# A change to a kernel

A Trainium2 kernel in Tile for eight cores. Each change is traced through the code before it is run; then its result is given, and at the end why.

## The inputs

From the reference program:

~~~python
kernel_name = 'mk_xattn_ffn_d1_seqx_r8_694b48'
~~~

The reference program's inputs, by name, type and shape, before any split over the cores:

~~~text
x: bfloat16 [8, 256, 128]
ctx_2048: bfloat16 [8, 512, 256]
L0_xattn_w_qkv: bfloat16 [384, 128]
L0_xattn_w_proj: bfloat16 [128, 128]
L0_xattn_b_proj: bfloat16 [128]
L0_ffn_conf_w: bfloat16 [8, 128]
L0_ffn_conf_b: bfloat16 [8]
L0_ffn_gate_w: bfloat16 [8, 512, 128]
L0_ffn_up_w: bfloat16 [8, 512, 128]
L0_ffn_down_w: bfloat16 [8, 128, 512]
L0_ffn_wealth: bfloat16 [8]
~~~

## The kernel

This version passes the check below.

~~~python
from concourse import bass, mybir
from concourse.masks import make_identity
F32 = mybir.dt.float32
BF = mybir.dt.bfloat16
ACT = mybir.ActivationFunctionType
ALU = mybir.AluOpType
AX = mybir.AxisListType
ENG = mybir.EngineType
SAFE = 60.0
GROUPS = [list(range(8))]
def input_shard_spec():
    d = ("core_a", "core_b", "hbm")
    return {
        "x": (d, None, None),
        "ctx_2048": (d, None, None),
        "L0_ffn_gate_w": (d, None, None),
        "L0_ffn_up_w": (d, None, None),
        "L0_ffn_down_w": (d, None, None),
    }
def kernel(tc, ins, outs):
    nc = tc.nc
    out = outs[0]
    x, ctx = ins["x"], ins["ctx_2048"]
    NI = 2
    with (
        tc.sbuf_pool(name="const", bufs=1) as cp,
        tc.sbuf_pool(name="work", bufs=3) as wp,
        tc.sbuf_pool(name="pexp", bufs=9) as pp,
        tc.psum_pool(name="psS", bufs=3) as psS,
        tc.psum_pool(name="psA", bufs=2) as psA,
    ):
        x_sb = cp.tile([128, 2, 128], BF, name="x_sb")
        wq_sb = cp.tile([128, 3, 128], BF, name="wq_sb")
        ctx_sb = cp.tile([128, 4, 256], BF, name="ctx_sb")
        nc.sync.dma_start(out=x_sb[:, 0, :], in_=x[0, 0:128, :])
        nc.sync.dma_start(out=wq_sb[:], in_=ins["L0_xattn_w_qkv"][:, :].rearrange("(t p) c -> p t c", p=128))
        nc.sync.dma_start(out=ctx_sb[:], in_=ctx[0].rearrange("(t p) c -> p t c", p=128))
        nc.sync.dma_start(out=x_sb[:, 1, :], in_=x[0, 128:256, :])
        gw_sb = cp.tile([128, 4, 128], BF, name="gw_sb")
        uw_sb = cp.tile([128, 4, 128], BF, name="uw_sb")
        dw_sb = cp.tile([128, 512], BF, name="dw_sb")
        nc.sync.dma_start(out=gw_sb[:], in_=ins["L0_ffn_gate_w"][0].rearrange("(t p) c -> p t c", p=128))
        nc.sync.dma_start(out=uw_sb[:], in_=ins["L0_ffn_up_w"][0].rearrange("(t p) c -> p t c", p=128))
        nc.sync.dma_start(out=dw_sb[:], in_=ins["L0_ffn_down_w"][0])
        wp_sb = cp.tile([128, 128], BF, name="wp_sb")
        nc.sync.dma_start(out=wp_sb[:], in_=ins["L0_xattn_w_proj"][:, :])
        cw_sb = cp.tile([8, 128], BF, name="cw_sb")
        nc.sync.dma_start(out=cw_sb[:], in_=ins["L0_ffn_conf_w"][:, :])
        bp_sb = cp.tile([128, 128], BF, name="bp_sb")
        nc.sync.dma_start(out=bp_sb[:], in_=ins["L0_xattn_b_proj"][:].partition_broadcast(128))
        cb_sb = cp.tile([1, 8], BF, name="cb_sb")
        nc.sync.dma_start(out=cb_sb[:], in_=ins["L0_ffn_conf_b"][:].unsqueeze(0))
        we_sb = cp.tile([128, 8], BF, name="we_sb")
        nc.sync.dma_start(out=we_sb[:], in_=ins["L0_ffn_wealth"][:].partition_broadcast(128))
        with tc.manual_schedule(engines={ENG.PE, ENG.Activation, ENG.DVE, ENG.Pool}):
            ident = cp.tile([128, 128], BF, name="ident")
            msk = cp.tile([128, 16], BF, name="msk")
            warm = cp.tile([128, 512], BF, name="warm")
            epst = cp.tile([128, 1], F32, name="epst")
            ones1 = cp.tile([1, 128], BF, name="ones1")
            hwe = cp.tile([128, 8], F32, name="hwe")
            neghalf = cp.tile([128, 1], F32, name="neghalf")
            vx = cp.tile([128, 6, 16, 9], BF, name="vx")
            iota8 = cp.tile([128, 8], F32, name="iota8")
            okt = cp.tile([16, 2], BF, name="okt")
            aT_fb = cp.tile([128, 256], BF, name="aT_fb")
            nc.vector.memset(warm[:], 0.0)
            nc.vector.memset(epst[:], 1e-5)
            wqm = cp.tile([128, 544], BF, name="wqm")
            nc.vector.memset(wqm[:], 0.0)
            qfull = cp.tile([128, 2, 16, 128], BF, name="qfull")
            nc.vector.memset(qfull[:, 0], 0.0)
            make_identity(nc, ident[:])
            nc.gpsimd.memset(msk[:], 1.0)
            nc.gpsimd.affine_select(out=msk[:], in_=msk[:], pattern=[[-8, 16]], base=0, channel_multiplier=1, compare_op=ALU.is_ge, fill=0.0)
            nc.gpsimd.affine_select(out=msk[:], in_=msk[:], pattern=[[8, 16]], base=7, channel_multiplier=-1, compare_op=ALU.is_ge, fill=0.0)
            nc.gpsimd.memset(neghalf[:], -0.5)
            nc.gpsimd.memset(ones1[:], 1.0)
            nc.gpsimd.memset(vx[:, :, :, 8:9], 1.0)
            nc.gpsimd.iota(iota8[:], pattern=[[1, 8]], base=0, channel_multiplier=0, allow_small_or_imprecise_dtypes=True)
            def ln_first(src):
                st = wp.tile([128, 6], F32, name="st")
                nc.vector.bn_stats(out=st[:], in_=src)
                return st
            def ln_second(st, act=False):
                mv = wp.tile([128, 2], F32, name="mv")
                rs = wp.tile([128, 1], F32, name="rs")
                nc.vector.bn_aggr(out=mv[:], in_=st[:])
                if act:
                    nc.scalar.activation(out=rs[:], in_=mv[:, 1:2], func=ACT.Sqrt, bias=epst[:])
                    nc.vector.reciprocal(out=rs[:], in_=rs[:])
                else:
                    nc.vector.tensor_scalar(out=mv[:, 1:2], in0=mv[:, 1:2], scalar1=1e-5, scalar2=None, op0=ALU.add)
                    nc.gpsimd.tensor_tensor(out=rs[:], in0=mv[:, 1:2], in1=neghalf[:], op=ALU.pow)
                return mv, rs
            def ln_apply(src, dst, mv, rs):
                nc.vector.tensor_scalar(out=dst, in0=src, scalar1=mv[:, 0:1], scalar2=rs[:], op0=ALU.subtract, op1=ALU.mult)
            xn = cp.tile([128, 2, 128], BF, name="xn")
            wqT = cp.tile([128, 3, 128], BF, name="wqT")
            kT = cp.tile([128, 768], BF, name="kT")
            xnT = cp.tile([128, 256], BF, name="xnT")
            qT = cp.tile([128, 256], BF, name="qT")
            qblk = cp.tile([128, 2, 4, 128], BF, name="qblk")
            def warm_up(n):
                ps = psS.tile([128, 2, 512], F32, name="wps", tag="s")
                for i in range(n):
                    nc.tensor.matmul(ps[:, 0, :], warm[:, 0:128], warm[:], start=True, stop=True)
            def xn_transpose(t):
                ps = psA.tile([128, 128], BF, name="pst", tag="a")
                nc.tensor.transpose(ps[:], xn[:, t, :], ident[:])
                nc.vector.tensor_copy(out=xnT[:, t * 128:(t + 1) * 128], in_=ps[:])
            def q_block(t, ps, fills):
                for j in range(4):
                    nc.tensor.matmul(ps(j), wqm[:, j * 128:(j + 1) * 128], xnT[:, t * 128:(t + 1) * 128], start=True, stop=True)
                fills()
            def q_spread(t):
                for hq in range(4):
                    r = slice(hq * 32, hq * 32 + 32)
                    nc.vector.tensor_copy(out=qfull[r, t, hq * 4:hq * 4 + 4, :], in_=qblk[r, t])
            warm_up(6)
            mv0, rs0 = ln_second(ln_first(x_sb[:, 0, :]), True)
            nc.scalar.preload_act_table_set("exp_and_others")
            ps = psS.tile([128, 3, 128], BF, name="pst", tag="s")
            psk = psS.tile([128, 4, 128], BF, name="pst", tag="s")
            for t in range(3):
                nc.tensor.transpose(ps[:, t, :], wq_sb[:, t, :], ident[:])
            for t in range(2):
                nc.tensor.transpose(psk[:, t, :], ctx_sb[:, t, 0:128], ident[:])
            ln_apply(x_sb[:, 0, :], xn[:, 0, :], mv0, rs0)
            nc.vector.tensor_copy(
                out=wqm[:].rearrange("p (j x) -> p j x", x=136)[:, :, 0:128].rearrange("p j (a b) -> p j a b", b=32)[:, :, :, 0:8],
                in_=ps[:, 0, :].rearrange("p (a j d) -> p j a d", j=4, d=8))
            st1 = ln_first(x_sb[:, 1, :])
            xn_transpose(0)
            for t in range(2, 4):
                nc.tensor.transpose(psk[:, t, :], ctx_sb[:, t, 0:128], ident[:])
            nc.scalar.copy(out=kT[:, 0:512], in_=psk[:].rearrange("p a b -> p (a b)"))
            mv1, rs1 = ln_second(st1)
            nc.vector.tensor_copy(out=wqT[:], in_=ps[:])
            psq = [psA.tile([128, 512], F32, name="psq", tag="a") for _ in range(2)]
            def q_fill0():
                for b, e in ((0, nc.vector.tensor_copy), (1, nc.scalar.copy)):
                    e(out=qblk[:, 0, 2 * b:2 * b + 2, :], in_=psq[b][:, 0:256].rearrange("p (j c) -> p j c", c=128))
            q_block(0, lambda j: psq[j // 2][:, (j % 2) * 128:(j % 2) * 128 + 128], q_fill0)
            ln_apply(x_sb[:, 1, :], xn[:, 1, :], mv1, rs1)
            q_spread(0)
            nc.gpsimd.memset(okt[:, 1:2], 1.0)
            nc.gpsimd.memset(qfull[:, 1], 0.0)
            nc.gpsimd.memset(aT_fb[:], 0.0)
            nc.gpsimd.tensor_copy(out=vx[:, 0:4, :, 0:8], in_=ctx_sb[:, :, 128:256].rearrange("p t (h d) -> p t h d", d=8))
            SC = 8 ** -0.5
            x1 = cp.tile([128, 2, 128], F32, name="x1")
            x2 = cp.tile([128, 2, 128], BF, name="x2")
            x2T = cp.tile([128, 256], BF, name="x2T")
            comb = cp.tile([128, 2, 8], F32, name="comb")
            xb = cp.tile([128, 2, 128], F32, name="xb")
            ob = cp.tile([128, 2, 128], BF, name="ob")
            wT = [cp.tile([128, 4, 128], BF, name=f"wT{j}") for j in range(3)]
            wall = [cp.tile([128, 8, 4, 128], BF, name=f"wall{j}") for j in range(3)]
            wpT = cp.tile([128, 128], BF, name="wpT")
            cwT = cp.tile([128, 8], BF, name="cwT")
            sps, pes = {}, {}
            def s_mm(g):
                t, j = divmod(g, 12)
                sps[g] = sp = psS.tile([128, 2, 512], F32, name="sp", tag="s")
                for b in range(2):
                    kt, hq = divmod(2 * j + b, 4)
                    if g < 2:
                        r = slice(hq * 32, hq * 32 + 32)
                        nc.tensor.matmul(sp[:, b, :], kT[r, kt * 128:(kt + 1) * 128], qblk[r, t, :, :].rearrange("p a b -> p (a b)"), start=True, stop=True)
                    else:
                        nc.tensor.matmul(sp[:, b, :], kT[:, kt * 128:(kt + 1) * 128],
                                         qfull[:, t, hq * 4:hq * 4 + 4, :].rearrange("p a b -> p (a b)"), start=True, stop=True)
            def s_exp(g):
                sp = sps.pop(g)
                pes[g] = pe = pp.tile([128, 2, 4, 128], BF, name="pe", tag="pe")
                nc.scalar.activation(out=pe[:].rearrange("p a b c -> p a (b c)"), in_=sp[:], func=ACT.Exp, scale=SC)
            def pv_unit(o, pe, j):
                for b in range(2):
                    u = 2 * j + b
                    kt, hq = u // 4, u % 4
                    for hh in range(4):
                        h = hq * 4 + hh
                        nc.tensor.matmul(o[:, h, :], pe[:, b, hh, :], vx[:, kt, h, :],
                                         start=(u == 0 and hh == 0), stop=(kt == 5), skip_group_check=True)
            def self_x():
                xn_transpose(1)
            def self_kq():
                qk = psA.tile([128, 2, 256], F32, name="qk", tag="a")
                nc.tensor.matmul(qk[:, 0, :], wqT[:, 1, :], xnT[:], start=True, stop=True)
                nc.tensor.matmul(qk[:, 1, :], wqT[:, 0, :], xnT[:], start=True, stop=True)
                nc.vector.tensor_copy(out=kT[:, 512:768], in_=qk[:, 0, :])
                nc.vector.tensor_copy(out=qT[:], in_=qk[:, 1, :])
            def self_q1():
                psq = psA.tile([128, 4, 128], F32, name="psq", tag="a")
                q_block(1, lambda j: psq[:, j, :], lambda: nc.vector.tensor_copy(out=qblk[:, 1], in_=psq[:]))
            def self_v():
                vs = psA.tile([128, 2, 128], F32, name="vs", tag="a")
                for t in range(2):
                    nc.tensor.matmul(vs[:, t, :], xnT[:, t * 128:(t + 1) * 128], wqT[:, 2, :], start=True, stop=True)
                nc.vector.tensor_copy(out=vx[:, 4:6, :, 0:8], in_=vs[:].rearrange("p t (h d) -> p t h d", d=8))
            def wtrans(j):
                srcw = (gw_sb, uw_sb, dw_sb)[j]
                ps = psA.tile([128, 4, 128], BF, name="pst", tag="a")
                for t in range(4):
                    s = srcw[:, t, :] if j < 2 else srcw[:, t * 128:(t + 1) * 128]
                    nc.tensor.transpose(ps[:, t, :], s, ident[:])
                nc.vector.tensor_copy(out=wT[j][:], in_=ps[:])
            def wgather():
                with tc.collective(replica_groups=GROUPS, shared_outs=[w[:] for w in wall], sems=3) as cc:
                    for j in range(3):
                        cc.remote_dma_broadcast_einops(
                            wall[j][:].rearrange("p r a b -> p r (a b)"), wT[j][:].rearrange("p a b -> p (a b)"), remote_sem=cc.sems[j], repeat="R p f -> S p R f")
                    for j in range(3):
                        cc.wait_inc(cc.sems[j], 16, acquire=[wall[j][:]])
            def small_trans():
                ps = psA.tile([128, 2, 128], BF, name="pst", tag="a")
                nc.tensor.transpose(ps[:, 0, :], wp_sb[:], ident[:])
                nc.tensor.transpose(ps[:, 1, 0:8], cw_sb[:], ident[0:8, 0:8])
                nc.vector.tensor_copy(out=wpT[:], in_=ps[:, 0, :])
                nc.vector.tensor_copy(out=cwT[:], in_=ps[:, 1, 0:8])
                nc.gpsimd.tensor_scalar(out=hwe[:], in0=we_sb[:], scalar1=0.5, scalar2=None, op0=ALU.mult)
                for t in range(2):
                    nc.gpsimd.tensor_tensor(out=xb[:, t, :], in0=x_sb[:, t, :], in1=bp_sb[:], op=ALU.add)
            def chain(t, o):
                S = {}
                def d0():
                    rd = wp.tile([128, 16], F32, name="rd")
                    nc.vector.reciprocal(out=rd[:], in_=o[:, :, 8])
                    S["a"] = a = wp.tile([128, 16, 8], BF, name="a")
                    nc.vector.tensor_tensor(out=a[:], in0=o[:, :, 0:8], in1=rd[:].unsqueeze(2).to_broadcast([128, 16, 8]), op=ALU.mult)
                def p1():
                    ps = psA.tile([128, 128], BF, name="pst", tag="a")
                    nc.tensor.transpose(ps[:], S["a"][:].rearrange("p h d -> p (h d)"), ident[:])
                    S["aT"] = aT = wp.tile([128, 128], BF, name="aT")
                    nc.vector.tensor_copy(out=aT[:], in_=ps[:])
                def p2a():
                    pj = psA.tile([128, 128], F32, name="pj", tag="a")
                    nc.tensor.matmul(pj[:], aT_fb[:, t * 128:(t + 1) * 128], wpT[:], start=True, stop=False)
                    nc.tensor.matmul(pj[:], S["aT"][:], wpT[:], start=False, stop=True)
                    nc.vector.tensor_tensor(out=x1[:, t, :], in0=pj[:], in1=xb[:, t, :], op=ALU.add)
                def p2b():
                    S["mv"], S["rs"] = ln_second(ln_first(x1[:, t, :]))
                def p2c():
                    ln_apply(x1[:, t, :], x2[:, t, :], S["mv"], S["rs"])
                def p3():
                    ps = psA.tile([128, 128], BF, name="pst", tag="a")
                    nc.tensor.transpose(ps[:], x2[:, t, :], ident[:])
                    nc.vector.tensor_copy(out=x2T[:, t * 128:(t + 1) * 128], in_=ps[:])
                def p4():
                    S["lg"] = lg = psA.tile([128, 8], F32, name="lg", tag="a")
                    nc.tensor.matmul(lg[:], ones1[:], cb_sb[:], start=True, stop=False)
                    nc.tensor.matmul(lg[:], x2T[:, t * 128:(t + 1) * 128], cwT[:], start=False, stop=True)
                def p5():
                    S["z"] = z = wp.tile([128, 8], F32, name="z")
                    nc.scalar.activation(out=z[:], in_=S["lg"][:], func=ACT.Tanh, scale=0.5)
                def p6a():
                    z = S["z"]
                    nc.vector.scalar_tensor_tensor(out=z[:], in0=z[:], scalar=1.0, in1=hwe[:], op0=ALU.add, op1=ALU.mult)
                    S["m8"] = m8 = wp.tile([128, 8], F32, name="m8")
                    nc.vector.max(out=m8[:], in_=z[:])
                def p6b():
                    z, m8 = S["z"], S["m8"]
                    S["dl"] = dl = wp.tile([128, 1], F32, name="dl")
                    nc.vector.tensor_tensor(out=dl[:], in0=m8[:, 0:1], in1=m8[:, 1:2], op=ALU.subtract)
                    i8 = wp.tile([128, 8], mybir.dt.uint32, name="i8")
                    nc.vector.max_index(i8[:], m8[:], z[:])
                    idf = wp.tile([128, 2], F32, name="idf")
                    nc.gpsimd.tensor_copy(out=idf[:], in_=i8[:, 0:2])
                    hot = [wp.tile([128, 8], F32, name=f"hot{i}") for i in range(2)]
                    for i in range(2):
                        nc.gpsimd.tensor_scalar(out=hot[i][:], in0=iota8[:], scalar1=idf[:, i:i + 1], scalar2=0.5, op0=ALU.is_equal, op1=ALU.mult)
                    S["sum"] = sm = wp.tile([128, 8], F32, name="sm")
                    S["dif"] = df = wp.tile([128, 8], F32, name="df")
                    nc.gpsimd.tensor_tensor(out=df[:], in0=hot[0][:], in1=hot[1][:], op=ALU.subtract)
                    nc.gpsimd.tensor_tensor(out=sm[:], in0=hot[0][:], in1=hot[1][:], op=ALU.add)
                def p7a():
                    nc.scalar.activation(out=S["dl"][:], in_=S["dl"][:], func=ACT.Tanh, scale=0.5)
                def p7b():
                    nc.vector.scalar_tensor_tensor(out=comb[:, t, :], in0=S["dif"][:], scalar=S["dl"][:], in1=S["sum"][:], op0=ALU.mult, op1=ALU.add)
                return dict(d0=d0, p1=p1, p2a=p2a, p2b=p2b, p2c=p2c, p3=p3, p4=p4, p5=p5, p6a=p6a, p6b=p6b, p7a=p7a, p7b=p7b)
            def f_gu(t, e):
                gu = psS.tile([128, 2, 4, 128], F32, name="gu", tag="s")
                for half in range(2):
                    for c in range(4):
                        nc.tensor.matmul(gu[:, half, c, :], wall[half][:, e, c, :], x2T[:, t * 128:(t + 1) * 128], start=True, stop=True)
                return gu
            F = {}
            def f_gu_(u):
                F[u] = {"gu": f_gu(*u)}
            def f_silu(u, tanh=False):
                F[u]["sil"] = sil = wp.tile([128, 4, 128], BF, name="sil")
                if tanh:
                    nc.scalar.activation(out=sil[:], in_=F[u]["gu"][:, 0], func=ACT.Tanh, scale=0.5)
                else:
                    nc.scalar.activation(out=sil[:], in_=F[u]["gu"][:, 0], func=ACT.Silu)
            def f_mul(u, tanh=False):
                gu, sil = F[u]["gu"], F[u]["sil"]
                F[u]["hh"] = hh = wp.tile([128, 4, 128], BF, name="hh")
                if tanh:
                    th = wp.tile([128, 4, 128], BF, name="th")
                    nc.vector.scalar_tensor_tensor(out=th[:], in0=sil[:], scalar=1.0, in1=gu[:, 0], op0=ALU.add, op1=ALU.mult)
                    nc.vector.scalar_tensor_tensor(out=hh[:], in0=gu[:, 1], scalar=0.5, in1=th[:], op0=ALU.mult, op1=ALU.mult)
                else:
                    nc.vector.tensor_tensor(out=hh[:], in0=gu[:, 1], in1=sil[:], op=ALU.mult)
            def f_down(u):
                t, e = u
                F[u]["dn"] = dn = psA.tile([128, 128], F32, name="dn", tag="a")
                for c in range(4):
                    nc.tensor.matmul(dn[:], F[u]["hh"][:, c, :], wall[2][:, e, c, :], start=(c == 0), stop=(c == 3))
            def f_acc(u):
                t, e = u
                dn = F.pop(u)["dn"]
                if e < 6:
                    sc = wp.tile([128, 128], F32, name="sc")
                    if t == 1 or e >= NI:
                        nc.scalar.activation(out=sc[:], in_=dn[:], func=ACT.Copy, scale=comb[:, t, e:e + 1])
                    else:
                        nc.vector.tensor_scalar(out=sc[:], in0=dn[:], scalar1=comb[:, t, e:e + 1], scalar2=None, op0=ALU.mult)
                    nc.gpsimd.tensor_tensor(out=x1[:, t, :], in0=sc[:], in1=x1[:, t, :], op=ALU.add)
                else:
                    nc.vector.scalar_tensor_tensor(
                        out=(x1 if e < 7 else ob)[:, t, :], in0=dn[:], scalar=comb[:, t, e:e + 1], in1=x1[:, t, :], op0=ALU.mult, op1=ALU.add)
            every = cp.tile([128, 2, 8, 128], BF, name="every")
            def send(t):
                with tc.collective(replica_groups=GROUPS, shared_outs=[every[:, t]], sems=1) as cc:
                    cc.remote_dma_broadcast_einops(every[:, t], ob[:, t, :], remote_sem=cc.sems[0], repeat="R p f -> S p R f")
                    cc.wait_inc(cc.sems[0], 16, acquire=[every[:, t]])
                nc.sync.dma_start(out=out[:, t * 128:(t + 1) * 128, :].rearrange("b p c -> p b c"), in_=every[:, t])
            sq = cp.tile([128, 1024], BF, name="sq")
            nmax = cp.tile([16, 4], F32, name="nmax")
            flag = cp.tile([1, 1], mybir.dt.int32, name="flag")
            af = cp.tile([128, 2, 16, 8], BF, name="af")
            def sq_ctx():
                nc.vector.tensor_tensor(out=sq[:, 0:512], in0=kT[:, 0:512], in1=kT[:, 0:512], op=ALU.mult)
            def sq_self():
                nc.vector.tensor_tensor(out=sq[:, 512:768], in0=kT[:, 512:768], in1=kT[:, 512:768], op=ALU.mult)
                nc.vector.tensor_tensor(out=sq[:, 768:1024], in0=qT[:], in1=qT[:], op=ALU.mult)
            def norm_ctx():
                pn = psA.tile([16, 512], F32, name="pn", tag="a")
                nc.tensor.matmul(pn[:], msk[:], sq[:, 0:512], start=True, stop=True)
                nc.vector.tensor_reduce(out=nmax[:, 0:1], in_=pn[:], axis=AX.X, op=ALU.max)
            def norm_self():
                pn = psA.tile([16, 2, 256], F32, name="pn", tag="a")
                nc.tensor.matmul(pn[:].rearrange("p a b -> p (a b)"), msk[:], sq[:, 512:1024], start=True, stop=True)
                nc.vector.tensor_reduce(out=nmax[:, 1:3], in_=pn[:], axis=AX.X, op=ALU.max)
                nc.vector.scalar_tensor_tensor(out=nmax[:, 3:4], in0=nmax[:, 0:1], scalar=nmax[:, 1:2], in1=nmax[:, 2:3], op0=ALU.max, op1=ALU.mult)
                nc.vector.tensor_scalar(out=okt[:, 0:1], in0=nmax[:, 3:4], scalar1=8.0 * SAFE * SAFE, scalar2=None, op0=ALU.is_le)
            pfs = {}
            def norm_count():
                pfs[0] = pf = psA.tile([1, 1], F32, name="pf", tag="a")
                nc.tensor.matmul(pf[:], okt[:, 0:1], okt[:, 1:2], start=True, stop=True)
            def norm_flag():
                nc.vector.tensor_scalar(out=flag[:], in0=pfs[0][:], scalar1=15.5, scalar2=None, op0=ALU.is_lt)
            def true_max_attention():
                for t in range(2):
                    with tc.For_i(0, 16) as h:
                        ql_t = wp.tile([128, 128], BF, name="ql")
                        nc.vector.tensor_tensor(out=ql_t[:], in0=qT[:, t * 128:(t + 1) * 128], in1=msk[:, bass.ds(h, 1)].to_broadcast([128, 128]), op=ALU.mult)
                        ql = ql_t[:]
                        sp = psS.tile([128, 2, 512], F32, name="sp", tag="s")
                        sf = sp[:].rearrange("p a b -> p (a b)")
                        nc.tensor.matmul(sf[:, 0:512], ql, kT[:, 0:512], start=True, stop=True)
                        nc.tensor.matmul(sf[:, 512:768], ql, kT[:, 512:768], start=True, stop=True)
                        nm = wp.tile([128, 1], F32, name="nm")
                        nc.vector.tensor_reduce(out=nm[:], in_=sf[:, 0:768], axis=AX.X, op=ALU.max)
                        nc.vector.tensor_scalar(out=nm[:], in0=nm[:], scalar1=-SC, scalar2=None, op0=ALU.mult)
                        pq = wp.tile([128, 768], BF, name="pq")
                        nc.scalar.activation(out=pq[:], in_=sf[:, 0:768], func=ACT.Exp, scale=SC, bias=nm[:])
                        pt = psA.tile([128, 6, 128], BF, name="pt", tag="a")
                        for kt in range(6):
                            nc.tensor.transpose(pt[:, kt, :], pq[:, kt * 128:(kt + 1) * 128], ident[:])
                        pT = wp.tile([128, 6, 128], BF, name="pT")
                        nc.vector.tensor_copy(out=pT[:], in_=pt[:])
                        of = sf[:, 768:777]
                        for kt in range(6):
                            nc.tensor.matmul(of, pT[:, kt, :], vx[:, kt, bass.ds(h, 1), :].rearrange("p a b -> p (a b)"), start=(kt == 0), stop=(kt == 5))
                        rf = wp.tile([128, 1], F32, name="rf")
                        nc.vector.reciprocal(out=rf[:], in_=of[:, 8:9])
                        nc.vector.tensor_scalar(out=af[:, t, bass.ds(h, 1), :].rearrange("p a b -> p (a b)"), in0=of[:, 0:8], scalar1=rf[:], scalar2=None, op0=ALU.mult)
                    pt = psA.tile([128, 128], BF, name="pt", tag="a")
                    nc.tensor.transpose(pt[:], af[:, t].rearrange("p h d -> p (h d)"), ident[:])
                    nc.vector.tensor_copy(out=aT_fb[:, t * 128:(t + 1) * 128], in_=pt[:])
                nc.vector.memset(kT[:], 0.0)
                nc.vector.memset(qfull[:], 0.0)
                nc.vector.memset(vx[:, :, :, 0:8], 0.0)
                for pe in pes.values():
                    nc.vector.memset(pe[:], 1.0)
                for o in O.values():
                    nc.vector.memset(o[:], 0.0)
                for sp in sps.values():
                    nc.vector.memset(sp[:], 0.0)
            def do_if():
                fv = nc.values_load(flag[0:1, 0:1], min_val=0, max_val=1, skip_runtime_bounds_check_because="only whether it is zero is used")
                with tc.If(fv, preferred_fallthrough_block=False):
                    true_max_attention()
            O = {}
            def pv(g):
                t, j = divmod(g, 12)
                if j == 0:
                    O[t] = psA.tile([128, 16, 9], F32, name="o", tag="a")
                pv_unit(O[t], pes.pop(g), j)
            C = {}
            def ch(t, n):
                def f():
                    if t not in C:
                        C[t] = chain(t, O[t])
                    C[t][n]()
                return f
            def fn(f, *a):
                return lambda: f(*a)
            us = [(0, e) for e in range(8)]
            items = {
                0: [],
                1: [self_kq],
                2: [fn(wtrans, 1), self_v],
                3: [fn(wtrans, 2), wgather, sq_ctx],
                4: [sq_self, norm_ctx],
                5: [norm_self, fn(pv, 0), fn(pv, 1)],
                6: [fn(pv, 2), fn(pv, 3), norm_count, norm_flag],
                7: [self_q1, fn(q_spread, 1), fn(pv, 4)],
                8: [fn(pv, 5), fn(pv, 6)],
                9: [do_if, fn(pv, 7)],
                10: [fn(pv, 8), fn(pv, 9)],
                11: [small_trans, fn(pv, 10)],
                12: [fn(pv, 11), ch(0, "d0")],
                13: [ch(0, "p1"), fn(pv, 12)],
                14: [ch(0, "p2a"), ch(0, "p2b"), fn(pv, 13)],
                15: [ch(0, "p2c"), fn(pv, 14)],
                16: [fn(pv, 15)],
                17: [ch(0, "p3"), fn(pv, 16)],
                18: [ch(0, "p4"), fn(f_gu_, us[0]), fn(pv, 17)],
                19: [ch(0, "p5"), ch(0, "p6a"), ch(0, "p6b"), fn(pv, 18)],
                20: [fn(f_silu, us[0], True), fn(f_mul, us[0], True), fn(pv, 19)],
                21: [ch(0, "p7a"), ch(0, "p7b"), fn(pv, 20), fn(f_gu_, us[1])],
                22: [fn(f_down, us[0]), fn(f_acc, us[0]), fn(pv, 21)],
                23: [fn(f_silu, us[1], True), fn(f_mul, us[1], True), fn(pv, 22), fn(f_gu_, us[2]), fn(pv, 23), fn(f_down, us[1])],
            }
            s_mm(0)
            s_mm(1)
            wtrans(0)
            self_x()
            for g in range(24):
                s_exp(g)
                if g + 2 < 24:
                    s_mm(g + 2)
                for f in items[g]:
                    f()
            units = [(0, e) for e in range(NI, 8)] + [(1, e) for e in range(8)]
            n = len(units)
            ch(1, "d0")()
            f_acc(us[1])
            f_silu(units[0])
            f_gu_(units[1])
            ch(1, "p1")()
            f_gu_(units[2])
            ch(1, "p2a")()
            act = {4: "p5", 6: "p7a"}
            dve = {0: ["p2b"], 1: ["p2c"], 4: ["p6a"], 5: ["p6b"], 6: ["p7b"]}
            pe = {2: "p3", 3: "p4"}
            for k in range(n + 1):
                if k in act:
                    ch(1, act[k])()
                if k + 1 < n:
                    f_silu(units[k + 1])
                if k < n:
                    f_mul(units[k])
                for c in dve.get(k, ()):
                    ch(1, c)()
                if k >= 1:
                    f_down(units[k - 1])
                if k in pe:
                    ch(1, pe[k])()
                if k >= 1:
                    f_acc(units[k - 1])
                    if units[k - 1][1] == 7:
                        send(units[k - 1][0])
                    if k + 2 < n:
                        f_gu_(units[k + 2])
~~~

## The check

Each version is built for the chip and then run in the instruction-level simulator with its race detector on. The run must end, and the outputs must be finite and agree with the reference within bounds. A version can fail by a data race, a semaphore race, a deadlock, NaN or inf, wrong values, a read of memory that it has not written, or a refusal by the build. The simulator fills memory that was never written with NaN and refuses most reads of bytes that still belong to an earlier tile. Tile gives a tile its slot at its first write; tiles of one tag take their slots in the order in which the code first writes them, while other ready work may be reordered; a deadlock over slots is found when the kernel is built.

## Change 1, to the kernel above

~~~diff
--- before.py
+++ after.py
@@ -294,14 +294,16 @@
                     nc.scalar.activation(out=sil[:], in_=F[u]["gu"][:, 0], func=ACT.Tanh, scale=0.5)
                 else:
                     nc.scalar.activation(out=sil[:], in_=F[u]["gu"][:, 0], func=ACT.Silu)
-            def f_mul(u, tanh=False):
+            def f_mul(u, tanh=False, part=(0, 1)):
                 gu, sil = F[u]["gu"], F[u]["sil"]
-                F[u]["hh"] = hh = wp.tile([128, 4, 128], BF, name="hh")
-                if tanh:
-                    th = wp.tile([128, 4, 128], BF, name="th")
+                if tanh and 0 in part:
+                    F[u]["th"] = th = wp.tile([128, 4, 128], BF, name="th")
                     nc.vector.scalar_tensor_tensor(out=th[:], in0=sil[:], scalar=1.0, in1=gu[:, 0], op0=ALU.add, op1=ALU.mult)
-                    nc.vector.scalar_tensor_tensor(out=hh[:], in0=gu[:, 1], scalar=0.5, in1=th[:], op0=ALU.mult, op1=ALU.mult)
-                else:
+                if tanh and 1 in part:
+                    F[u]["hh"] = hh = wp.tile([128, 4, 128], BF, name="hh")
+                    nc.vector.scalar_tensor_tensor(out=hh[:], in0=gu[:, 1], scalar=0.5, in1=F[u]["th"][:], op0=ALU.mult, op1=ALU.mult)
+                if not tanh:
+                    F[u]["hh"] = hh = wp.tile([128, 4, 128], BF, name="hh")
                     nc.vector.tensor_tensor(out=hh[:], in0=gu[:, 1], in1=sil[:], op=ALU.mult)
             def f_down(u):
                 t, e = u
@@ -418,9 +420,9 @@
                 4: [sq_self, norm_ctx],
                 5: [norm_self, fn(pv, 0), fn(pv, 1)],
                 6: [fn(pv, 2), fn(pv, 3), norm_count, norm_flag],
-                7: [self_q1, fn(q_spread, 1), fn(pv, 4)],
-                8: [fn(pv, 5), fn(pv, 6)],
-                9: [do_if, fn(pv, 7)],
+                7: [fn(pv, 4)],
+                8: [do_if, self_q1, fn(q_spread, 1), fn(pv, 5)],
+                9: [fn(pv, 6), fn(pv, 7)],
                 10: [fn(pv, 8), fn(pv, 9)],
                 11: [small_trans, fn(pv, 10)],
                 12: [fn(pv, 11), ch(0, "d0")],
@@ -430,11 +432,11 @@
                 16: [fn(pv, 15)],
                 17: [ch(0, "p3"), fn(pv, 16)],
                 18: [ch(0, "p4"), fn(f_gu_, us[0]), fn(pv, 17)],
-                19: [ch(0, "p5"), ch(0, "p6a"), ch(0, "p6b"), fn(pv, 18)],
-                20: [fn(f_silu, us[0], True), fn(f_mul, us[0], True), fn(pv, 19)],
-                21: [ch(0, "p7a"), ch(0, "p7b"), fn(pv, 20), fn(f_gu_, us[1])],
-                22: [fn(f_down, us[0]), fn(f_acc, us[0]), fn(pv, 21)],
-                23: [fn(f_silu, us[1], True), fn(f_mul, us[1], True), fn(pv, 22), fn(f_gu_, us[2]), fn(pv, 23), fn(f_down, us[1])],
+                19: [ch(0, "p5"), fn(f_silu, us[0], True), ch(0, "p6a"), ch(0, "p6b"), fn(f_mul, us[0], True), fn(pv, 18)],
+                20: [fn(pv, 19)],
+                21: [ch(0, "p7a"), ch(0, "p7b"), fn(f_gu_, us[1]), fn(pv, 20)],
+                22: [fn(f_silu, us[1], True), fn(f_mul, us[1], True), fn(f_down, us[0]), fn(f_acc, us[0]), fn(pv, 21)],
+                23: [fn(pv, 22), fn(f_gu_, us[2]), fn(pv, 23)],
             }
             s_mm(0)
             s_mm(1)
@@ -448,13 +450,16 @@
                     f()
             units = [(0, e) for e in range(NI, 8)] + [(1, e) for e in range(8)]
             n = len(units)
+            f_silu(units[0], True)
             ch(1, "d0")()
-            f_acc(us[1])
-            f_silu(units[0])
             f_gu_(units[1])
+            f_mul(units[0], True, (0,))
+            f_down(us[1])
             ch(1, "p1")()
             f_gu_(units[2])
+            f_mul(units[0], True, (1,))
             ch(1, "p2a")()
+            f_acc(us[1])
             act = {4: "p5", 6: "p7a"}
             dve = {0: ["p2b"], 1: ["p2c"], 4: ["p6a"], 5: ["p6b"], 6: ["p7b"]}
             pe = {2: "p3", 3: "p4"}
@@ -463,7 +468,7 @@
                     ch(1, act[k])()
                 if k + 1 < n:
                     f_silu(units[k + 1])
-                if k < n:
+                if 0 < k < n:
                     f_mul(units[k])
                 for c in dve.get(k, ()):
                     ch(1, c)()
~~~

### Trace

1. Hunks in order.
 - `f_mul`: gains `part`; the `th` handle moves into `F[u]["th"]`, and `hh` is allocated only with part 1 or the plain form. Touches `wp` tags `th`, `hh`, and both halves of `gu`.
 - Items 7 to 9: `do_if` moves from 9 to 8; `self_q1` and `q_spread(1)` move from 7 to 8, behind `do_if`; `pv(5)` stays in 8, `pv(6)` moves to 9. Touches `psA` tag `a`, `qblk[:,1]`, `qfull[:,1]`, and the lists `pes`, `sps`, `O`.
 - Items 19 to 23: tanh and multiply of `us[0]` move to 19; tanh and multiply of `us[1]` to 22; `f_gu_(us[1])` goes before `pv(20)`; `f_down(us[1])` leaves 23.
 - After the loop: `units[0]` uses the tanh form, its multiply is split, and `f_down(us[1])` and `f_acc(us[1])` are placed around `p1` and `p2a`.
 - Main loop: `if 0 < k < n` skips the multiply for k = 0.

2. `f_mul` definitions. `units[0]` is (0,2), which is `us[2]`, and `F[(0,2)]` is created by `f_gu_(us[2])` in item 23. Part `(0,)` writes `F[u]["th"]`; part `(1,)` reads it and creates `hh`. `f_down(units[0])` at k=1 reads `F[u]["hh"]`, already set. For `us[0]` and `us[1]` the default `(0, 1)` runs both. Arithmetic: (tanh(g/2)+1)·g, then 0.5·up·th, equals up·silu(g). Each `scalar_tensor_tensor` has one tensor input in PSUM (`gu[:, 0]`, then `gu[:, 1]`); the Trainium skill's PSUM page says a VectorE instruction may take at most one. Legal.

3. Does any unit miss or repeat its multiply? k=0 is skipped, but `units[0]` was multiplied before. For k=1..13 `f_mul(units[k])` follows `f_silu(units[k])`, issued at k−1. `units[0]` gets `f_silu(units[0], True)` and matching `True` multiplies, so the forms agree. Closed.

4. Does the move of `do_if` leave the flag unwritten? `norm_count` and `norm_flag` remain in item 6, and `flag` is written there before the load in item 8. `okt[:, 0:1]` comes from `norm_self` in item 5. Closed.

5. What do the lists hold at `do_if`, traced at g=8? `s_exp(8)` popped score 8, and `s_mm(10)` has run, so `sps` = {9, 10}. `pv(0..4)` popped, so `pes` = {5, 6, 7, 8}. `O` = {0}. All of these are already written when the fallback's memsets touch them. PSUM tag `s`: two scores live, third slot available for the fallback's `sp` once exp 8 has read it. Tag `a`: `O[0]` holds one slot, `pf` ended at `norm_flag`, so `pt` has the other. No allocation blocks inside the branch.

6. On the taken branch, `nc.vector.memset(qfull[:], 0.0)` is now followed by `q_spread(1)`, which puts real queries of tile 1 back. Does that spoil the neutralised attention? The fallback also runs `nc.vector.memset(kT[:], 0.0)`, and every later `s_mm` with g≥11 multiplies that zeroed `kT`. Finite queries times zero give scores of 0 and exponentials of 1. `vx[..., 0:8]` is zero and column 8 stays one, so numerators are zero and denominators positive. For `O[0]`, zeroed after `pv(4)`, the remaining j=5..11 cover keys kt=3..5 for every head. Units 0 to 9 had already written every head's columns, so their bits are set and later matmuls add to zero. `aT_fb` carries the result. The restored queries are harmless.

7. Are the queries for tile 1 ready when first needed? `s_mm(12)` is the first with t=1 and is issued at g=10; `q_spread(1)` is in item 8. Its source `qblk[:, 1]` is filled by `self_q1` just before it. The Pool zeroing of `qfull[:, 1]` comes earlier in the code, and Tile tracks that write-after-write. `psq` of `self_q1` takes the `a` slot beside `O[0]`. Closed.

8. `pexp` with 9 slots: at g=5, 6 live; at g=8, entries 5..8, so 4; at g=9, 6..9. Never near 9.

9. Tag `s` slots around the gate/up tiles. g=18: scores 19, 20 and gate/up of `us[0]`: 3. g=19: exp 19 frees one, score 21 takes it; the `us[0]` multiply ends in item 19. g=20: 21, 22. g=21: exp 21 frees, score 23 taken, then gate/up of `us[1]`: 22, 23, gu = 3. Placing `f_gu_(us[1])` before `pv(20)` is safe, since the slots that tag `s` needs are released by the `us[0]` multiply of item 19 and by exp 20 and exp 21, none of which waits for `pv(20)`. g=22: 23 and gu, which `f_mul(us[1])` releases. g=23: `us[2]`. Afterwards `units[1]` and `units[2]` make 3; `units[3]` waits until k=1, after `f_mul(units[0], True, (1,))` and `f_mul(units[1])`. No excess.

10. Tag `a`, two slots, at the end. `O[1]` is live until `d0`. In item 22 `dn` of `us[0]` uses the other slot and `f_acc` frees it. After the loop, in order: `d0` reads `O[1]`; `f_down(us[1])` writes `dn`; `p1` writes `pst`; `p2a` writes `pj`; `f_acc(us[1])` reads `dn`. Could `pj` wait for `dn`, whose reader stands behind `p2a`'s add on DVE? `pst` is read and released by the `aT` copy in `p1`, so `pj` takes that slot while `dn` keeps its own. Slots come from a free pool, as `O[1]` staying live through `pj`, `pst`, `lg` and `dn` also requires. Peak 2, no cycle.

11. Engine order after the loop, checked for a cycle. PE: gate/up of `units[1]`, down of `us[1]` (needs `hh` from item 22), `p1`, gate/up of `units[2]`, `p2a`. DVE: `d0`, th, aT copy, hh, `x1` add, scale of `us[1]`. Each dependency points backwards in code order. `th` needs only tanh on ACT, issued after exp 23.

12. Router data: `f_acc(us[0])` in item 22 reads `comb[:, 0, 0:1]`, written by `p7b` in 21. `p7a` reads `dl` from `p6b` in 19. `f_acc(us[1])` now follows `p2a`, but `x1[:, 0, :]` is the row it updates, while `p2a` writes `x1[:, 1, :]`. The next update of row 0 is `f_acc(units[0])` at k=1, later in code.

13. Work-pool tags: `sil`, `th` and `hh` have 3 slots each. In code order at most two `hh` overlap: those of `us[0]` and `us[1]` in item 22, and from k=1 those of `units[k - 1]` and `units[k]`. Fits. `F.pop(u)` in `f_acc(us[1])` runs after `f_down(us[1])` has set `dn`, so no missing key.

14. ScalarE tables: the skill's ScalarE page puts tanh in the set `exp_and_others`, and a load is inserted before any activation that needs one, so tanh instead of Silu for `units[0]` is not a value fault.

15. Weighing: no fault was found. The riskiest access is `pj` in `p2a` with `dn` of `us[1]` still held; it closes on `nc.vector.tensor_copy(out=aT[:], in_=ps[:])`, which frees the second slot. Next is `q_spread(1)` behind the fallback's zeroing, closed by the zeroed `kT`. The forecast is a pass.

Verdict before the run: it passes the check (chance of passing: 90 in 100).

### Result

The version passed the check.

## Why change 1 passed

A near version deadlocked:

~~~text
concourse.bass_interp.DeadlockException: Deadlock detected!
Tile pt_422 (needed by I-399, BassTileConditionalBlock from kernel.py::398) is waiting for a slot of tag 'a' of pool 'psA' (bufs=2); all of that tag's slots are held by o_328, psq_374.
If the tiles on a line above must be live at the same time, raise bufs= for their tag or give some of them another tag.
Core 0, ins I-496, InstTensorCopy from kernel.py::197 deadlocked waiting for instruction I-399, BassTileConditionalBlock from kernel.py::398 to start in instruction I-496
Core 0, ins I-497, InstTensorCopy from kernel.py::119 deadlocked waiting for instruction I-496, InstTensorCopy from kernel.py::197 to complete in instruction I-497
[cut]
~~~

From that version to this one:

~~~diff
--- before.py
+++ after.py
@@ -192,8 +192,7 @@
                 nc.vector.tensor_copy(out=kT[:, 512:768], in_=qk[:, 0, :])
                 nc.vector.tensor_copy(out=qT[:], in_=qk[:, 1, :])
-            q_late = []
             def self_q1():
                 psq = psA.tile([128, 4, 128], F32, name="psq", tag="a")
-                q_block(1, lambda j: psq[:, j, :], lambda: q_late.append(lambda: nc.vector.tensor_copy(out=qblk[:, 1], in_=psq[:])))
+                q_block(1, lambda j: psq[:, j, :], lambda: nc.vector.tensor_copy(out=qblk[:, 1], in_=psq[:]))
             def self_v():
                 vs = psA.tile([128, 2, 128], F32, name="vs", tag="a")
@@ -422,6 +421,6 @@
                 5: [norm_self, fn(pv, 0), fn(pv, 1)],
                 6: [fn(pv, 2), fn(pv, 3), norm_count, norm_flag],
-                7: [self_q1, fn(pv, 4)],
-                8: [do_if, lambda: q_late.pop()(), fn(q_spread, 1), fn(pv, 5)],
+                7: [fn(pv, 4)],
+                8: [do_if, self_q1, fn(q_spread, 1), fn(pv, 5)],
                 9: [fn(pv, 6), fn(pv, 7)],
                 10: [fn(pv, 8), fn(pv, 9)],
~~~

The tightest place is tag `a` of `psA`, with two slots, when `do_if` runs in item 8. `O[0]` holds one slot from `pv(0)` in item 5 until `d0` in item 12, so the fallback's `pt` tiles need the other. In this version that slot is free. `pf` is read by `norm_flag` in item 6, and `self_q1` allocates its `psq` only after `do_if`, copying it out at once through `lambda: nc.vector.tensor_copy(out=qblk[:, 1], in_=psq[:])`.

The near version ran `self_q1` in item 7 and kept that copy in `q_late`, popped only after `do_if`. The message states that `pt_422`, needed by the conditional block I-399, waits for tag `a` while its slots are held by `o_328` and `psq_374`. It also shows I-496, an InstTensorCopy, waiting for I-399 to start. This copy is the postponed `psq` reader: the message places it at line 197, and by the diff's hunk header line 197 of the near version is the `q_block` line whose lambda puts the copy into `q_late`. The block needs a slot that only a copy behind the block can release.

The deciding rule comes from the message: a tag's live tiles may not exceed `bufs`. The order of the `items` lists in the code keeps to it. With `q_spread(1)` behind `do_if`, `qfull[:, 1]` is also restored after the fallback's memset, which is harmless because `kT` stays zero.

On a chip. No chip run of this version is shown, and a pass in the simulator leaves that open.

The trace in hindsight. The forecast was right. Step 5 decided it: at `do_if` only `O[0]` holds an `a` slot, so `pt` gets the second; the near version's message confirms that count. Step 6 closes the taken branch by the zeroed `kT`; the printed result does not say which branch the check's inputs took.

Step 8 holds too: its three counts are all taken after `s_exp(g)` and before the `pv` calls of the same item, and `do_if` in item 8 also stands before `pv(5)`. The peak is 6, at g=5, when exponentials 0 to 5 exist before `pv(0)`; after g=9's `s_exp` entries 6 to 9 exist, 4 in all, so the bound of 9 holds.

Step 10 leaned on slots coming from a free pool.

To carry over. When a conditional block that allocates PSUM tiles is moved, count the tiles of each tag still live at its new place, and check that those with their last reader behind the block leave enough slots for the tiles that the block allocates.
